# A change to a kernel

A Trainium2 kernel in raw Bass. Each change is traced through the code before it is run; then its result is given, and at the end why.

## The inputs

From the reference program:

~~~python
kernel_name = 'mk_vit_tower_d2_tok_img256_r4_e4b103'
~~~

The reference program's inputs, by name, type and shape:

~~~text
x: float32 [4, 3, 224, 224]
L0_tok_ln1_g: float32 [192]
L0_tok_ln1_b: float32 [192]
L0_tok_W1: float32 [192, 64]
L0_tok_b1: float32 [64]
L0_tok_ln2_g: float32 [64]
L0_tok_ln2_b: float32 [64]
L0_tok_Wp1: float32 [64, 64]
L0_tok_bp1: float32 [64]
L0_tok_lnp_g: float32 [64]
L0_tok_lnp_b: float32 [64]
L0_tok_Wp2: float32 [64, 64]
L0_tok_bp2: float32 [64]
L0_attn_wq: float32 [64, 64]
L0_attn_wk: float32 [64, 64]
L0_attn_wv: float32 [64, 64]
L0_attn_wa: float32 [64, 128]
L0_attn_wg: float32 [64, 64]
L0_attn_wo: float32 [64, 64]
L0_attn_gn_weight: float32 [64]
L0_attn_gn_bias: float32 [64]
L0_attn_bias: float32 [64]
L0_ffn_sW1: float32 [64, 64]
L0_ffn_sb1: float32 [64]
L0_ffn_sW2: float32 [64, 128]
L0_ffn_sb2: float32 [128]
L0_ffn_sW3: float32 [128, 64]
L0_ffn_sb3: float32 [64]
L0_ffn_eW1: float32 [4, 64, 128]
L0_ffn_eb1: float32 [4, 128]
L0_ffn_eW2: float32 [4, 128, 64]
L0_ffn_eb2: float32 [4, 64]
L0_ffn_eW3: float32 [4, 64, 64]
L0_ffn_eb3: float32 [4, 64]
L0_ffn_gW: float32 [64, 4]
L0_ffn_gb: float32 [4]
L1_attn_Q: float32 [8, 32, 64]
L1_attn_K: float32 [8, 32, 64]
L1_attn_VO: float32 [8, 64, 64]
L1_ffn_router_w: float32 [8, 64]
L1_ffn_w1: float32 [8, 64, 64]
L1_ffn_b1: float32 [8, 64]
L1_ffn_w2: float32 [8, 64, 64]
L1_ffn_b2: float32 [8, 64]
~~~

## The kernel

This version passes the check below. Parts that the changes do not touch are left out, as marked.

~~~python
from contextlib import ExitStack
import numpy as np
import concourse.bass as bass
from concourse import mybir
from concourse.alu_op_type import AluOpType as ALU
F32 = mybir.dt.float32
F32R = mybir.dt.float32r
ACT = mybir.ActivationFunctionType
AX = mybir.AxisListType
B, C, IMG, PS = 4, 3, 224, 8
NP = IMG // PS
TOK = NP * NP
HALF = TOK // 2
HCOL = NP // 2
D = 64
FEAT = C * PS * PS
KF = FEAT // 2
REP = 3
# ... lines 19 to 21 left out
REST = HALF % T
OROWS = D + REST
HEADS, R = 8, 32
# ... lines 25 to 35 left out
OJ, OC = 2, HCOL // 2
GROUPS = 7
class Tally:
    def __init__(self, start=0):
        self.n, self.reg = start, 0
    def one(self):
        self.n += 1
        return 1
# ... lines 44 to 48 left out
    before = {t: t.n for t in per}
# ... lines 50 to 57 left out
TABLE_A = [("ident", 128), ("w1_t", FEAT), ("c64", D), ("ln1_g", 2), ("ln1_b", 2), ("b1", 1),
           ("wp1_t", 128), ("wp2_t", 128), ("wo_t", 128), ("wp2", 128),
           ("wg", 128), ("wo", 128), ("sw1", 128), ("ew1", E0 * 128), ("ew2", E0 * D),
           ("ew3", E0 // 2 * D), ("sw2", 2 * 128), ("sw3", D), ("gw", R), ("eb3", 128),
           ("sel0", E0 * 128), ("gb", 2 * E0), ("idx0", E0),
           ("qk", 2 * 2 * 2 * 128), ("vo", HEADS * D), ("fold", D), ("e63", 1),
           ("ln2_g", 1), ("ln2_b", 1), ("bp1", 1),
           ("lnp_g", 1), ("lnp_b", 1), ("bp2", 1), ("gn_w", 1), ("gn_b", 1), ("abias", 1),
           ("sb1", 1), ("eb1", E0), ("sb2", 1), ("eb2", E0 // 2), ("sb3", 1)]
TABLE_B = [("ident", 128), ("center", 128), ("mean", 128), ("router", R), ("mw1", PAIRS * 128),
           ("mw2", PAIRS * D), ("mb2", 128), ("sel1", E1 * 128), ("idx1", E1), ("mb1", PAIRS)]
def columns(table):
    at, out = 0, {}
    for name, n in table:
        out[name] = (at, at + n)
        at += n
    return out, at
COLS_A, WIDTH_A = columns(TABLE_A)
EARLY_A = COLS_A["wp1_t"][0]
COLS_B, WIDTH_B = columns(TABLE_B)
def build(nc, x, table_a, table_b, out):
    ctx = ExitStack()
    with ctx:
        def sem(name):
            return ctx.enter_context(nc.semaphore(name))
        def sb(stack, name, shape, dt=F32):
            return stack.enter_context(nc.sbuf_tensor(name, shape, dt))
        wb = sb(ctx, "wb", [128, WIDTH_B])
        H = sb(ctx, "H", [128, B, HALF])
        xhat = sb(ctx, "xhat", [128, B, HALF])
        eps = sb(ctx, "eps", [128, 1])
        means = sb(ctx, "means", [128, R])
        spread = sb(ctx, "spread", [128, 128])
        VB = sb(ctx, "VB", [128, HEADS, 2 * D + 2])
# ... lines 92 to 94 left out
        mhl = sb(ctx, "mhl", [T, 2 * NT], F32R)
        mT = sb(ctx, "mT", [2 * NT, T], F32R)
        reg1 = ExitStack()
        state = sb(reg1, "state", [128, B, HALF])
        act = sb(reg1, "act", [128, B, HALF])
        sel0r = sb(reg1, "sel0r", [96, E0 // 2, 2, 128], F32R)
        eb3r = sb(reg1, "eb3r", [96, 2, 128], F32R)
# ... lines 102 to 107 stand in the diff
        biasc = sb(reg1, "biasc", [128, 3])
        ycol = sb(reg1, "ycol", [128, 1])
        patches = ExitStack()
        X = sb(patches, "X", [T, C, PS, IMG])
        xn = sb(patches, "xn", [T, 2, 4, FEAT])
        xT = sb(patches, "xT", [KF, 2, 2, 4 * T])
# ... lines 114 to 118 left out
        h1 = sb(reg1, "h1", [128, E0, 2, HALF])
        h2 = sb(reg1, "h2", [128, E0 // 2, 2, HALF])
        s1 = sb(reg1, "s1", [128, HALF])
        s2 = sb(reg1, "s2", [128, 2, HALF])
        gate0 = Gate(lambda n, shape, dt=F32: sb(reg1, n, shape, dt), E0)
        wT0 = sb(reg1, "wT0", [96, HALF], F32R)
        reg1.close()
        reg1 = ExitStack()
        QKH = sb(reg1, "QKH", [128, 2, B * 2, TOK], F32R)
        QKL = sb(reg1, "QKL", [128, 2, B * 2, TOK], F32R)
# ... lines 129 to 146 left out
        reg1.close()
        reg1 = ExitStack()
        sqm = sb(reg1, "sqm", [128, B, HALF])
        rsm = sb(reg1, "rsm", [128, HALF])
        wT1 = sb(reg1, "wT1", [96, B, HALF], F32R)
        mb2r = sb(reg1, "mb2r", [96, 2, 128], F32R)
        sel1r = sb(reg1, "sel1r", [96, PAIRS, 2, 128], F32R)
        gate1 = Gate(lambda n, shape, dt=F32: sb(reg1, n, shape, dt), E1)
        HX = sb(reg1, "HX", [128, B, HALF])
        g1 = sb(reg1, "g1", [128, B, PAIRS, 2, HALF])
        Y = sb(reg1, "Y", [128, B, HALF])
        OT = sb(reg1, "OT", [OJ * NP, B, 2, OC * D])
        reg1.close()
        P = ctx.enter_context(nc.psum_tensor("P", [128, 8, 512], F32))
        def bank(n, w=HALF):
            return P[:, n, 0:w]
        def A(name, rows=128):
            lo, hi = COLS_A[name]
            return wa[0:rows, lo:hi]
        def Bt(name, rows=128):
            lo, hi = COLS_B[name]
            return wb[0:rows, lo:hi]
        def col(name, n=0, rows=128):
            lo = COLS_A[name][0] + n
            return wa[0:rows, lo:lo + 1]
        def square_buf(S):
            return sqm if S == 5 else sq
        def rstd_buf(S):
            return rsm if S == 5 else rs
        TOK2, POOL3, GATE, MOE0, ATT, MOE1 = range(6)
        pixels_in, wa_in, wb_in = sem("pixels_in"), sem("wa_in"), sem("wb_in")
        xf_in = [sem(f"xf_in{b}") for b in range(B)]
        vec_step, act_step = sem("vec_step"), sem("act_step")
        pair_full, pair_done, turned_full, turned_done = sem("pair_full"), sem("pair_done"), sem("turned_full"), sem("turned_done")
        gate_full, gate_used, base_ready = sem("gate_full"), sem("gate_used"), sem("base_ready")
        out_full, out_done = sem("out_full"), sem("out_done")
        w1_full, w1_ready, wp1_full, wp1_ready = sem("w1_full"), sem("w1_ready"), sem("wp1_full"), sem("wp1_ready")
        eps_set, woy_ready, sel0_ready, sel1_ready = sem("eps_set"), sem("woy_ready"), sem("sel0_ready"), sem("sel1_ready")
# ... lines 185 to 190 stand in the diff
        main_full, silu_ready, h0_ready = sem("main_full"), sem("silu_ready"), sem("h0_ready")
        h_ready = sem("h_ready")
        rows_cleared = sem("rows_cleared")
        logits_out, logits_turned = sem("logits_out"), sem("logits_turned")
        logits_full, expo_in, expo_out, gates_ready = (sem("logits_full"), sem("expo_in"), sem("expo_out"),
                                                       sem("gates_ready"))
        hid_full, hid_done = sem("hid_full"), sem("hid_done")
        wbc_full, wbc_done, moe_full = sem("wbc_full"), sem("wbc_done"), sem("moe_full")
        qk_full, qk_hi, qk_lo = sem("qk_full"), sem("qk_hi"), sem("qk_lo")
        qk_raw, pool_hi, qk_split = sem("qk_raw"), sem("pool_hi"), sem("qk_split")
        xv_full, xv_done, ones_set = sem("xv_full"), sem("xv_done"), sem("ones_set")
        slot_in = [sem(f"slot_in{s}") for s in range(4)]
        value_in = [sem(f"value_in{s}") for s in range(4)]
        mrow_in = [sem(f"mrow_in{s}") for s in range(4)]
        max_full, max_done, mhl_ready = sem("max_full"), sem("max_done"), sem("mhl_ready")
        turn_full, turn_done = sem("turn_full"), sem("turn_done")
        st_full, exp_done, av_done, ctx_done = sem("st_full"), sem("exp_done"), sem("av_done"), sem("ctx_done")
        proj_full, proj_done = sem("proj_full"), sem("proj_done")
        added, summed, join_full = sem("added"), sem("summed"), sem("join_full")
        stored = [sem(f"stored{b}") for b in range(B)]
# ... lines 211 to 252 left out
        def half_in_loop(s, u, c):
            return HEAD_HALVES * s + 2 * u + c
        def last_in_bank(j):
            return 2 if j < 2 else RING
        def wait_centred(engine, S, b):
            if S == TOK2:
# ... lines 259 to 268 stand in the diff
            return {TOK2: 3, MOE0: 0}.get(S, 4)
        def rstd_bank(S, b):
            return bank(4 + b if S == TOK2 else b) if S != MOE0 else rows_bank(S, b)
        def main_bank(S, b):
            return bank((4 if S == GATE else 0) + (b + 1) % B)
        LN, EXP, SILU = "natural_log", "exp_and_others", "silu_and_others"
        rows = out.rearrange("b (k i h j cd) d -> b i k h j (cd d)", k=REP, i=NP, h=2, j=OJ)
        def store(queue, b, j):
            queue.wait_ge(out_done, 2 * b + 2)
            for k in range(REP):
                queue.dma_start(rows[b, :, k, :, j, :], OT[j * NP:(j + 1) * NP, b, :, :]).then_inc(stored[b], 16)
        @block.sync
        def _(sync):
# ... lines 282 to 285 left out
            sync.dma_start(wa[:, EARLY_A:WIDTH_A], table_a[:, EARLY_A:WIDTH_A]).then_inc(wb_in, 16)
            sync.dma_start(wb[:, :], table_b).then_inc(wb_in, 16)
            def features_in(b):
                sync.wait_ge(normed, 4 * ATT + b + 1)
                for h in range(2):
                    sync.dma_start(XF[:, b, h * HALF:(h + 1) * HALF],
                                   xhat[h * D:(h + 1) * D, b, :]).then_inc(xf_in[b], 16)
            def fill_stacks(i, s):
                rows = slice(s * R, (s + 1) * R)
                for dst, src in ((Qs[0:R, s, :], QKH[rows, 0, i, :]), (Qs[R:2 * R, s, :], QKH[rows, 0, i, :]),
                                 (Qs[2 * R:3 * R, s, :], QKL[rows, 0, i, :]),
                                 (Ks[0:R, s, :], QKH[rows, 1, i, :]), (Ks[R:2 * R, s, :], QKL[rows, 1, i, :]),
                                 (Ks[2 * R:3 * R, s, :], QKH[rows, 1, i, :])):
                    sync.dma_start(dst.bitcast(F32), src.bitcast(F32)).then_inc(slot_in[s], 16)
            def fill_values(b, group, s):
                sync.dma_start(XVs[:, s, :], XV[:, b, :, :].rearrange("p t d -> p (t d)")).then_inc(value_in[s], 16)
                sync.dma_start(VBs[:, s, :], VB[:, group * 4 + s, :]).then_inc(value_in[s], 16)
# ... lines 303 to 307 left out
            sync.wait_ge(qk_lo, 4)
            fill_stacks(0, 0)
            features_in(1)
            fill_stacks(0, 1)
            features_in(2)
            features_in(3)
# ... lines 314 to 319 stand in the diff
                fill_values(0, 0, s)
            rows_to_stack(0, 1)
            def heads(i, b, group):
                for s in range(4):
                    sync.wait_ge(st_full, HEAD_HALVES * (4 * i + s + 1))
                    fill_stacks(i + 1, s)
# ... lines 326 to 342 left out
        def _(scalar):
            scalar.dma_start(wa[:, 0:EARLY_A], table_a[:, 0:EARLY_A]).then_inc(wa_in, 16)
            steps = Tally()
# ... lines 346 to 348 left out
            def turned_patches(g, p):
                scalar.wait_ge(turned, g + 1)
                for k in range(2):
                    nc.scalar.activation(xT[:, p, k, :], P[0:KF, 2 * p + k, 0:4 * T], ACT.Identity,
                                         bias=col("ln1_b", k, KF), scale=col("ln1_g", k, KF)).then_inc(xT_ready, 1)
            def tokens_out(g, p):
                scalar.wait_ge(patch_full, g + 1)
                nc.scalar.activation(
                    state.rearrange("p b (j i) -> p b j i", i=NP)[:, :, bass.ds(2 * g, 2), :].rearrange("p b j i -> p j b i"),
                    P[:, 4 + p, 0:2 * T].rearrange("p (j i b) -> p j b i", j=2, b=B), ACT.Identity,
                    bias=b1c[:, :]).then_inc(t0_done, 1)
            nc.scalar.preload_act_table_set("sqrt_and_others")
# ... lines 361 to 367 left out
                deviations(g + 1, 1 - p)
                turned_patches(g, p)
                tokens_out(g - 1, 1 - p)
            def two(i):
                cycle(2 * i + 1, 1)
                cycle(2 * i + 2, 0)
# ... lines 374 to 386 stand in the diff
                nc.scalar.preload_act_table_set(EXP)
                scalar.wait_ge(act_step, steps.now())
                nc.scalar.activation(rstd_buf(S)[:, :], rstd_buf(S)[:, :], ACT.Exp, scale=-0.5).then_inc(rstd_ready, 1)
            norm(TOK2)
            norm(POOL3)
            nc.scalar.preload_act_table_set(SILU)
            for b in range(B):
                scalar.wait_ge(normed, 4 * POOL3 + b + 1)
                nc.scalar.activation(act[:, b, :], xhat[:, b, :], ACT.Silu, bias=col("lnp_b"), scale=col("lnp_g"))\
                  .then_inc(silu_ready, 1)
            norm(GATE)
            nc.scalar.preload_act_table_set(SILU)
            for b in range(B):
                scalar.wait_ge(main_full, 2 * B + b + 1)
                nc.scalar.activation(state[:, b, :], bank(b), ACT.Silu).then_inc(silu_ready, 1)
            norm(MOE0)
            def exponents(n):
                scalar.wait_ge(expo_in, n + 1)
                if n == 0:
                    nc.scalar.activation(gate0.ex, gate0.dif, ACT.Exp).then_inc(expo_out, 1)
                elif n == 1:
                    nc.scalar.activation(gate0.e21, gate0.d21, ACT.Exp).then_inc(expo_out, 1)
                else:
                    nc.scalar.activation(gate0.e21, gate0.d21, ACT.Tanh, scale=-0.5).then_inc(expo_out, 1)
            def hidden(key, dst, func, bias=None, rows=128, width=HALF):
                k = HID[key]
                scalar.wait_ge(hid_full, k + 1)
                nc.scalar.activation(dst, P[0:rows, k % 4, 0:width], func, **({} if bias is None else dict(bias=bias)))\
                  .then_inc(hid_done, 1)
            for b in range(B + 1):
                c = b - 1
                if b >= 1:
                    if c >= 1:
                        scalar.wait_ge(moe_full, c)
                    for p in range(E0 // 2):
                        for h in range(2):
                            hidden(("l2", c, p, h), h2[:, p, h, :], ACT.Relu, col("eb2", p))
                            if (c, p, h) == (0, 0, 1):
                                exponents(2)
                    for h in range(2):
                        hidden(("s2", c, h), s2[:, h, :], ACT.Relu, col("sb2"))
                if b < B:
                    hidden(("s1", b), s1[:, :], ACT.Relu, col("sb1"))
                for e in range(E0):
                    if e == ROWS_AT and b >= 1:
                        hidden(("wT", c), wT0[:, :], ACT.Copy, rows=96)
                    if b < B:
                        for h in range(2):
                            hidden(("l1", b, e, h), h1[:, e, h, :], ACT.Relu, col("eb1", e))
# ... lines 436 to 444 left out
            def project_raw(b, n):
                q, g = QK_ORDER[n]
                m = 4 * (b - 1) + n
                for h in range(2):
                    scalar.wait_ge(qk_full, 8 * b + 2 * n + h + 1)
                    nc.scalar.activation(QKL[:, q, 2 * b + g, h * HALF:(h + 1) * HALF].bitcast(F32),
                                         bank(LATER_RING[m % 2][h]), ACT.Copy).then_inc(qk_raw, 1)
# ... lines 452 to 461 left out
            def max_rows(i, s, place):
                n, at = place
                scalar.wait_ge(turn_full, 4 * i + s + 1)
                nc.scalar.activation(mT[:, :], P[0:2 * NT, n, at:at + T], ACT.Copy).then_inc(turn_done, 1)
            for j in range(LEAD):
                if j == 8:
                    max_rows(0, 0, FIRST_ROWS)
                if j in BETWEEN:
                    kind, *at = BETWEEN[j]
                    if kind == "qk":
                        project_raw(*at)
                    else:
                        values_out(*at)
# ... lines 475 to 479 left out
            def context_out(n, first):
# ... lines 481 to 483 left out
                nc.scalar.activation(CT[:, :], bank(6), ACT.Copy).then_inc(ctx_done, 1)
# ... lines 485 to 496 left out
            norm(MOE1)
            nc.scalar.preload_act_table_set("gelu_and_others")
            def gelu(m):
                scalar.wait_ge(pair_full, m + 1)
                n = hidden_pair(m)
                nc.scalar.activation(g1[:, m // PAIRS, m % PAIRS, :, :], P[:, n:n + 2, 0:HALF], ACT.Gelu,
                                     bias=Bt("mb1")[:, m % PAIRS:m % PAIRS + 1]).then_inc(pair_done, 1)
# ... lines 504 to 511 left out
                scalar.wait_ge(out_full, 2 * b + part + 1)
                nc.scalar.activation(OT[:, b, :, :].rearrange("p h (c d) -> p h c d", d=D)[:, :, c0:c1, :],
                                     P[0:OJ * NP, part, 0:(c1 - c0) * 128].rearrange("p (c h d) -> p h c d", h=2, d=D),
                                     ACT.Copy).then_inc(out_done, 1)
            for b in range(B):
                for part in range(2):
                    rows_out_of(b, part)
# ... lines 519 to 524 stand in the diff
                        k = 8 * (b - 1) + 2 * n + h
                        cols = (slice(None), q, 2 * b + g, slice(h * HALF, (h + 1) * HALF))
                        pool.wait_ge(qk_raw, k + 1)
                        nc.gpsimd.tensor_copy(QKH[cols], QKL[cols].bitcast(F32)).then_inc(pool_hi, 1)
                        pool.wait_ge(pool_hi, k + 1)
                        nc.gpsimd.tensor_tensor(QKL[cols], QKL[cols].bitcast(F32), QKH[cols].bitcast(F32), ALU.subtract)\
                          .then_inc(qk_split, 1)
            def add_head(b, h):
                pool.wait_ge(proj_done, HEADS * b + h + 1)
                if h == 0:
                    nc.gpsimd.tensor_copy(OUT[:, b, :], part[:, 0, :]).then_inc(added, 1)
                else:
                    pool.wait_ge(added, HEADS * b + h)
                    nc.gpsimd.tensor_tensor(OUT[:, b, :], OUT[:, b, :], part[:, h % HG % 3, :], ALU.add).then_inc(added, 1)
            for n in range(NH - 1):
                add_head(n // HEADS, n % HEADS)
            pool.wait_ge(join_full, 1)
            nc.gpsimd.memset(gate1.wsp[:, :, :].bitcast(F32), 0.0).then_inc(rows_cleared, 1)
            for b in range(B):
                pool.wait_ge(normed, 4 * MOE1 + b + 1)
                nc.gpsimd.tensor_tensor(HX[:, b, :], H[:, b, :], xhat[:, b, :], ALU.add).then_inc(base_ready, 1)
        @block.tensor
        def _(pe):
            def mm(dst, lhsT, rhs, start=True, stop=True, **more):
                return nc.tensor.matmul(dst, lhsT, rhs, start=start, stop=stop, **more)
            pe.wait_ge(wa_in, 16)
            w1_t = A("w1_t", D)
            for k in range(2):
                mm(P[0:KF, 7, k * D:(k + 1) * D], w1_t[:, k * KF:(k + 1) * KF], A("c64", D))
            for h in range(2):
                last = mm(P[h * D:(h + 1) * D, 7, FEAT:FEAT + 1], A("c64", D), A("b1", D))
            last.then_inc(w1_full, 1)
            def turn(g, p):
                pe.wait_ge(xn_ready, g + 1)
                for q in range(4):
                    for k in range(2):
                        last = nc.tensor.transpose(P[0:KF, 2 * p + k, q * T:(q + 1) * T], xn[:, p, q, k * KF:(k + 1) * KF],
                                                   A("ident", T)[:, 0:T])
# ... lines 563 to 575 left out
                turn(2 * i + 2, 0)
                project(2 * i + 1, 1)
            repeat(pe, 0, 3, {}, two)
            project(6, 0)
            def norm(S, source=None, count=None, meanwhile=None):
                if source is not None:
                    for b in range(B):
# ... lines 583 to 589 stand in the diff
                    for b in range(B):
                        meanwhile(b)
                pe.wait_ge(rstd_ready, S + 1)
                for b in range(B):
                    if S != TOK2:
                        pe.wait_ge(copied, B * (S - POOL3) + b + 1)
# ... lines 596 to 619 stand in the diff
            def token_rows(b):
                if b == B - 1:
                    pe.wait_ge(act_step, GATE + 1)
                mm(main_bank(GATE, b), A("wp2"), act[:, b, :]).then_inc(main_full, 1)
# ... lines 624 to 636 stand in the diff
                mm(main_bank(MOE0, b), woy[:, :], state[:, b, :]).then_inc(main_full, 1)
            norm(MOE0, meanwhile=gated_rows)
            def logits(weights, S):
                for b in range(B):
                    pe.wait_ge(normed, 4 * S + b + 1)
                    last = mm(P[b * R:(b + 1) * R, 4, 0:HALF], weights, xhat[:, b, :])
                last.then_inc(logits_full, 1)
            def turn_logits(gate, n):
                pe.wait_ge(logits_out, n)
                for ct in range(NGT):
                    last = nc.tensor.transpose(P[0:GT, 4, ct * 128:(ct + 1) * 128], gate.lt[:, ct * GT:(ct + 1) * GT], Bt("ident"))
                last.then_inc(logits_turned, 1)
            def bank_of(key, first):
# ... lines 650 to 653 left out
                elif k < size:
                    pe.wait_ge(h_ready, B)
                return n
            def gate_rows(n, wsp, b, full):
                for ct in range(NGT):
                    last = nc.tensor.transpose(P[0:96, n, ct * GT:(ct + 1) * GT], wsp[:, ct * B + b, :].bitcast(F32),
                                               Bt("ident", GT)[:, 0:GT])
                last.then_inc(full, 1)
            ew2 = A("ew2").rearrange("p (e n) -> p e n", e=E0)
            ew3 = A("ew3").rearrange("p (e n) -> p e n", e=E0 // 2)
            sw2 = A("sw2").rearrange("p (h n) -> p h n", h=2)
            ew1 = A("ew1").rearrange("p (e n) -> p e n", e=E0)
            def shared_first(b):
                mm(bank(bank_of(("s1", b), 0)), A("sw1"), xhat[:, b, :]).then_inc(hid_full, 1)
            def first_layer(b, amid=None):
                for e in range(E0):
                    if e == ROWS_AT and amid is not None:
                        amid()
                    for h in range(2):
                        n, rows = bank_of(("l1", b, e, h), 0), slice(h * D, (h + 1) * D)
                        mm(bank(n), ew1[rows, e, :], xhat[rows, b, :]).then_inc(hid_full, 1)
# ... lines 675 to 681 left out
            def rows_of(b):
                if b == 0:
                    pe.wait_ge(gates_ready, 1)
                gate_rows(bank_of(("wT", b), 0), gate0.wsp, b, hid_full)
            def broadcast_gate(sel, rows, n):
                if n >= 2:
                    pe.wait_ge(wbc_done, n - 1)
                mm(bank(WBC_BANKS[n % 2]), sel, rows).then_inc(wbc_full, 1)
            logits(A("gw"), MOE0)
            shared_first(0)
            turn_logits(gate0, 1)
            first_layer(0)
            second_layer(0, 0)
            for b in range(B):
                second_layer(b, 1)
                pe.wait_ge(hid_done, HID["s1", b] + 1)
                for h in range(2):
                    rows = slice(h * D, (h + 1) * D)
                    mm(bank(bank_of(("s2", b, h), 0)), sw2[rows, h, :], s1[rows, :]).then_inc(hid_full, 1)
                if b + 1 < B:
                    shared_first(b + 1)
                    first_layer(b + 1, lambda: rows_of(b))
                else:
# ... lines 705 to 711 stand in the diff
                    pe.wait_ge(h_ready, B + b)
                for part in range(2):
                    mm(bank(7), eb3r[:, part, :], wT0[:, :], part == 0, False, skip_group_check=True)
                for h in range(2):
                    mm(P[h * D:(h + 1) * D, 7, 0:HALF], A("sw3"), s2[:, h, :], False, False, skip_group_check=True)
                for m in range(2, E0):
# ... lines 718 to 726 left out
            norm(ATT, h_ready, lambda b: B + b + 1)
            qk = A("qk").rearrange("p (q g h n) -> p q g h n", q=2, g=2, h=2)
            def project_pair(b, n):
                q, g = QK_ORDER[n]
                m = 4 * (b - 1) + n
                for h in range(2):
# ... lines 733 to 742 left out
                    rows = slice(h * D, (h + 1) * D)
                    mm(bank(banks[h]), qk[rows, q, g, h, :], xhat[rows, b, :]).then_inc(qk_full, 1)
            def turn_values(b):
# ... lines 746 to 752 left out
                for t in range(NT):
                    last = nc.tensor.transpose(P[0:T, XV_BANK, t * D:(t + 1) * D], XF[:, b, t * T:(t + 1) * T],
                                               Bt("ident", D)[:, 0:D])
                last.then_inc(xv_full, 1)
            pe.wait_ge(normed, 4 * ATT + 1)
            for n in range(4):
                project_pair(0, n)
            pe.wait_ge(normed, 4 * ATT + B)
# ... lines 761 to 774 left out
            def max_turn(i, s, place):
                n, at = place
                pe.wait_ge(mhl_ready, 4 * i + s + 1)
                nc.tensor.transpose(P[0:2 * NT, n, at:at + T], mhl[:, :].bitcast(F32), Bt("ident", T)[:, 0:T]).then_inc(turn_full, 1)
# ... lines 779 to 850 left out
            for b in range(B):
                if b < B - 1:
                    pe.wait_ge(added, HEADS * (b + 1))
# ... lines 854 to 859 left out
                for h in range(2):
                    own = slice(h * D, h * D + REST)
# ... lines 862 to 866 left out
            def hidden_layer(m):
                if m >= 2:
                    pe.wait_ge(pair_done, m - 1 if m <= 3 * PAIRS else m)
                for h in range(2):
                    rows = slice(h * D, (h + 1) * D)
# ... lines 872 to 935 left out
        def _(vector):
            steps = Tally()
            def own():
                vector.wait_ge(vec_step, steps.now())
            nc.vector.memset(eps[:, :], EPS).then_inc(eps_set, 1)
            nc.vector.memset(VB[:, :, :], 0.0).then_inc(vec_step, steps.one())
            nc.vector.memset(means[:, :], 0.0).then_inc(vec_step, steps.one())
# ... lines 943 to 946 left out
            def stats(g, p):
                for q in range(4):
                    nc.vector.bn_stats(bst[:, p, q, :], pixels(g, q)).then_inc(vec_step, steps.one())
# ... lines 950 to 953 left out
            def apply(g, p):
                vector.wait_ge(sd_ready, g + 1)
                nc.vector.reciprocal(ri[:, p, :], sd[:, p, :]).then_inc(vec_step, steps.one())
                own()
                for q in range(4):
                    last = nc.vector.tensor_scalar(xn[:, p, q, :].rearrange("p (r w) -> p r w", w=PS), pixels(g, q),
                                                   mv[:, p, q, 0:1], ri[:, p, q:q + 1], ALU.subtract, ALU.mult)
# ... lines 961 to 966 left out
            own()
# ... lines 968 to 977 left out
                cycle(2 * i + 2, 0)
            repeat(vector, 0, 2, {steps: 10}, two)
            cycle(5, 1)
            apply(6, 0)
            def split_weights(hi, lo, w):
                nc.vector.tensor_copy(hi, w).then_inc(vec_step, steps.one())
# ... lines 984 to 996 stand in the diff
                for b in range(B):
# ... lines 998 to 1037 stand in the diff
                    nc.vector.tensor_scalar(H[:, b, :], main_bank(GATE, b), col("bp2"), None, ALU.add).then_inc(h0_ready, 1)
            def gate_out():
                vector.wait_ge(h0_ready, B)
                for b in range(B):
                    vector.wait_ge(main_full, 3 * B + b + 1)
                    nc.vector.scalar_tensor_tensor(H[:, b, :], main_bank(MOE0, b), col("abias"), H[:, b, :], ALU.add, ALU.add)\
                      .then_inc(h_ready, 1)
            norm(GATE, tokenizer_out)
            norm(MOE0, gate_out)
            def tt(o, a, b_, op):
                nc.vector.tensor_tensor(o, a, b_, op).then_inc(vec_step, steps.one())
                own()
            def reduce(o, a, op):
                nc.vector.tensor_reduce(o, a, AX.X, op).then_inc(vec_step, steps.one())
                own()
            def copy_logits(gate, n):
                vector.wait_ge(logits_full, n)
                nc.vector.tensor_copy(gate.lt[:, :], bank(4)).then_inc(logits_out, 1)
            def gating():
                N, E = B * NGT * 2, E0
                gate, idx = gate0, A("idx0", GT).unsqueeze(1).broadcast_to([GT, N, E])
# ... lines 1059 to 1062 left out
                tt(gate.a.rearrange("p (n h) e -> p n (h e)", h=2), lg, A("gb", GT).unsqueeze(1).broadcast_to([GT, N // 2, 2 * E]), ALU.add)
# ... lines 1064 to 1066 left out
                nc.vector.scalar_tensor_tensor(gate.s1[:, :, :], gate.dif, 0.0, idx, ALU.is_equal, ALU.mult)                  .then_inc(vec_step, steps.one())
                own()
                reduce(gate.m[:, :], gate.s1[:, :, :], ALU.max)
                tt(gate.s1[:, :, :], gate.s1[:, :, :], over(gate.m), ALU.is_equal)
                nc.vector.scalar_tensor_tensor(gate.p[:, :, :], gate.s1[:, :, :], -1e30, gate.dif, ALU.mult, ALU.add)                  .then_inc(vec_step, steps.one())
                own()
# ... lines 1073 to 1076 left out
                reduce(gate.v1[:, :], gate.ex, ALU.add)
                nc.vector.reciprocal(gate.v1[:, :], gate.v1[:, :]).then_inc(vec_step, steps.one())
                own()
                vector.wait_ge(expo_out, 2)
                nc.vector.scalar_tensor_tensor(gate.d21, gate.e21, -1.0, gate.v1[:, :], ALU.add, ALU.mult).then_inc(expo_in, 1)
                tt(gate.s2[:, :, :], gate.s2[:, :, :], idx, ALU.mult)
                reduce(gate.m[:, :], gate.s2[:, :, :], ALU.max)
                tt(gate.s2[:, :, :], gate.s2[:, :, :], over(gate.m), ALU.is_equal)
                vector.wait_ge(expo_out, 3)
                nc.vector.tensor_scalar(gate.v1[:, :], gate.e21, 0.5, 0.5, ALU.mult, ALU.add).then_inc(vec_step, steps.one())
                nc.vector.tensor_scalar(gate.v2[:, :], gate.e21, -0.5, 0.5, ALU.mult, ALU.add).then_inc(vec_step, steps.one())
                own()
                tt(gate.s1[:, :, :], gate.s1[:, :, :], over(gate.v1), ALU.mult)
# ... lines 1090 to 1095 stand in the diff
                nc.vector.tensor_tensor(lo, w, hi.bitcast(F32), ALU.subtract).then_inc(gates_ready, 1)
            copy_logits(gate0, 1)
            gating()
            def times_gate(n, buf):
                vector.wait_ge(wbc_full, n + 1)
                nc.vector.tensor_tensor(buf, bank(WBC_BANKS[n % 2]), buf, ALU.mult).then_inc(wbc_done, 1)
            for b in range(B):
# ... lines 1103 to 1105 left out
                nc.vector.scalar_tensor_tensor(H[:, b, :], bank(7), col("sb3"), H[:, b, :], ALU.add, ALU.add)\
                  .then_inc(h_ready, 1)
            norm(ATT)
            for n, (q, g) in enumerate(QK_ORDER):
                for h in range(2):
                    cols = (slice(None), q, g, slice(h * HALF, (h + 1) * HALF))
                    vector.wait_ge(qk_hi, 2 * n + h + 1)
                    nc.vector.tensor_tensor(QKL[cols], bank(FIRST_RING[n % 2][h]), QKH[cols].bitcast(F32), ALU.subtract)\
                      .then_inc(qk_lo, 1)
            def row_max(i, s, t, c, n):
                vector.wait_ge(max_full, HEAD_HALVES * (4 * i + s) + 2 * t + c + 1)
                nc.vector.tensor_reduce(mx[:, s % 2, c, t:t + 1], bank(n)[0:T, :], AX.X, ALU.max)\
                  .then_inc(max_done, 1)
            def minus_max(i, s, turns):
                vector.wait_ge(max_done, 14 * (4 * i + s) + 14)
                nc.vector.tensor_tensor(mxf[:, :], mx[:, s % 2, 0, :], mx[:, s % 2, 1, :], ALU.max).then_inc(vec_step, steps.one())
                own()
                if not (isinstance(turns, int) and turns == 0):
                    vector.wait_ge(turn_full, turns)
                nc.vector.tensor_scalar(mhl[:, 0:NT], mxf[:, :], -1.0, None, ALU.mult).then_inc(vec_step, steps.one())
                own()
                nc.vector.scalar_tensor_tensor(mhl[:, NT:2 * NT], mxf[:, :], -1.0, mhl[:, 0:NT].bitcast(F32),
                                               ALU.mult, ALU.subtract).then_inc(mhl_ready, 1)
            def divide(i, s, first=False):
                got = P[0:OROWS, OUT_BANK, 0:NT * (D + 1)].rearrange("p (t d) -> p t d", d=D + 1)
                vector.wait_ge(proj_full, 4 * i + s + 1)
                nc.vector.reciprocal(zi[:, :], got[:, :, D]).then_inc(vec_step, steps.one())
                own()
                if s == 3:
                    vector.wait_ge(added, 4 * i + 1)
                elif s == 0 and not first:
                    vector.wait_ge(added, 4 * i)
                nc.vector.tensor_tensor(part[:, s % 3, :].rearrange("p (t d) -> p t d", d=D), got[:, :, 0:D],
                                        zi[:, :].unsqueeze(2).broadcast_to([OROWS, NT, D]), ALU.mult).then_inc(proj_done, 1)
# ... lines 1140 to 1161 left out
            nc.vector.tensor_tensor(OUT[:, B - 1, :], OUT[:, B - 1, :], part[:, 0, :], ALU.add).then_inc(summed, 1)
            for b in range(B):
                vector.wait_ge(join_full, b + 1)
                nc.vector.tensor_tensor(H[:, b, :], bank(2 + b), H[:, b, :], ALU.add).then_inc(h_ready, 1)
            def operands():
                nc.vector.tensor_copy(sel1r[:, :, :, :], Bt("sel1", 96).rearrange("p (e h n) -> p e h n", e=PAIRS, h=2))\
                  .then_inc(sel1_ready, 1)
                split_weights(mb2r[:, 0, :], mb2r[:, 1, :], Bt("mb2", 96)).then_inc(sel1_ready, 1)
            norm(MOE1, operands)
            copy_logits(gate1, 2)
            def route():
# ... lines 1173 to 1178 left out
                nc.vector.tensor_copy(gate.p.rearrange("p (n h) e -> p n (h e)", h=2), lg).then_inc(vec_step, steps.one())
# ... lines 1180 to 1182 left out
                nc.vector.scalar_tensor_tensor(gate.s1[:, :, :], gate.p[:, :, :], 0.0, idx, ALU.is_equal, ALU.mult)\
                  .then_inc(vec_step, steps.one())
# ... lines 1185 to 1187 left out
                nc.vector.scalar_tensor_tensor(gate.p[:, :, :], gate.s1[:, :, :], -1e30, gate.p[:, :, :], ALU.mult, ALU.add)\
                  .then_inc(vec_step, steps.one())
# ... lines 1190 to 1197 left out
                nc.vector.tensor_scalar(gate.v1[:, :], gate.e21, 0.5, 0.5, ALU.mult, ALU.add).then_inc(vec_step, steps.one())
                nc.vector.tensor_scalar(gate.v2[:, :], gate.e21, -0.5, 0.5, ALU.mult, ALU.add).then_inc(vec_step, steps.one())
# ... lines 1200 to 1206 left out
                nc.vector.tensor_copy(hi, w).then_inc(vec_step, steps.one())
# ... lines 1208 to 1213 left out
            def block_sum(b):
# ... lines 1215 to 1217 left out
                nc.vector.tensor_tensor(Y[:, b, :].rearrange("p (c j i) -> p c j i", c=OC, j=OJ),
                                        bank(MOE1_BANKS[b % 2]).rearrange(order, c=OC, j=OJ),
                                        HX[:, b, :].rearrange(order, c=OC, j=OJ), ALU.add).then_inc(h_ready, 1)
            for m in range(B * PAIRS):
# ... lines 1222 to 1224 left out
                nc.vector.tensor_tensor(g1[:, b, p, :, :], P[:, n:n + 2, 0:HALF], g1[:, b, p, :, :], ALU.mult).then_inc(gate_used, 1)
# ... lines 1226 to 1238 left out
        self.wsp = tile(f"gate{E}_wsp", [GT, B * NGT, 96], F32R)
def kernel(**inputs):
# ... lines 1241 to 1287 left out
    fold = np.eye(D, dtype=np.float32)
# ... lines 1289 to 1312 left out
    table_b = table(COLS_B, WIDTH_B, common | {
        "router": padded(diag(moe1["router_w"].T)), "mw1": stacked(moe1["w1"].transpose(1, 0, 2)),
        "mw2": moe1["w2"].reshape(PAIRS, 128, D).transpose(1, 0, 2), "mb2": gate_biases(moe1["b2"]),
        "sel1": pair_selectors(E1), "idx1": np.tile(np.arange(E1, 0, -1, dtype=np.float32), (128, 1)),
# ... lines 1317 to 1324 left out
~~~

## The check

Each version is built for the chip and then run in the instruction-level simulator with its race detector on. The run must end, and the outputs must be finite and agree with the reference within bounds. A version can fail by a data race, a semaphore race, a deadlock, NaN or inf, wrong values, a read of memory that it has not written, or a refusal by the build. The simulator fills memory that was never written with NaN and refuses most reads of bytes that still belong to an earlier tile.

## Change 1, to the kernel above

~~~diff
--- before.py
+++ after.py
@@ -102,6 +102,7 @@
         woy = sb(reg1, "woy", [128, 128])
         w1c = sb(reg1, "w1c", [KF, 2, D])
         wp1c = sb(reg1, "wp1c", [128, 128])
+        wp1g = sb(reg1, "wp1g", [128, 128])
         wp2c = sb(reg1, "wp2c", [128, 128])
         woyc = sb(reg1, "woyc", [128, 128])
         b1c = sb(reg1, "b1c", [128, 1])
@@ -185,6 +186,7 @@
         stats_ready, sd_ready, xn_ready = sem("stats_ready"), sem("sd_ready"), sem("xn_ready")
         turned, xT_ready, patch_full, t0_done = sem("turned"), sem("xT_ready"), sem("patch_full"), sem("t0_done")
         vo_full, vb_ready = sem("vo_full"), sem("vb_ready")
+        bias_in, bias_full, rows0_cleared = sem("bias_in"), sem("bias_full"), sem("rows0_cleared")
         means_set, copied, rstd_full = sem("means_set"), sem("copied"), sem("rstd_full")
         centred, squared, var_full, rstd_ready, normed = (sem("centred"), sem("squared"), sem("var_full"),
                                                           sem("rstd_ready"), sem("normed"))
@@ -259,10 +261,14 @@
                 engine.wait_ge(t0_done, GROUPS)
             elif S == POOL3:
                 engine.wait_ge(main_full, b + 1)
+            elif S == MOE0:
+                engine.wait_ge(copied, B * (S - POOL3) + b + 1)
             else:
                 engine.wait_ge(centred, 4 * (S - GATE) + b + 1)
         def bias_of(S):
-            return biasc[:, S - POOL3:S - POOL3 + 1] if S in (POOL3, GATE, MOE0) else None
+            return biasc[:, S - POOL3:S - POOL3 + 1] if S in (POOL3, GATE) else None
+        def squared_by_vector(S):
+            return range(B // 2, B) if S == TOK2 else range(0)
         def rows_bank(S, b):
             return bank(4 + b if S == MOE0 else b)
         def var_bank(S):
@@ -314,6 +320,7 @@
             for s in range(2, 4):
                 fill_stacks(0, s)
             sync.wait_ge(xv_done, 1)
+            sync.wait_ge(vb_ready, 1)
             fill_values(0, 0, 0)
             rows_to_stack(0, 0)
             for s in range(1, 4):
@@ -374,13 +381,18 @@
             repeat(scalar, 0, 2, {}, two)
             cycle(5, 1)
             turned_patches(6, 0)
+            nc.scalar.preload_act_table_set(LN)
             tokens_out(5, 1)
             tokens_out(6, 0)
             def norm(S):
-                nc.scalar.preload_act_table_set(LN)
+                if S != TOK2:
+                    nc.scalar.preload_act_table_set(LN)
                 for b in range(B):
+                    if b in squared_by_vector(S):
+                        continue
                     wait_centred(scalar, S, b)
-                    nc.scalar.activation(square_buf(S)[:, b, :], state[:, b, :] if S == TOK2 else rows_bank(S, b), ACT.Square,
+                    rows = state[:, b, :] if S == TOK2 else xhat[:, b, :] if S == MOE0 else rows_bank(S, b)
+                    nc.scalar.activation(square_buf(S)[:, b, :], rows, ACT.Square,
                                          **({} if bias_of(S) is None else dict(bias=bias_of(S)))).then_inc(squared, 1)
                 scalar.wait_ge(var_full, S + 1)
                 nc.scalar.activation(rstd_buf(S)[:, :], bank(var_bank(S)), ACT.Ln, bias=eps[:, :]).then_inc(act_step, steps.one())
@@ -519,6 +531,8 @@
             store(scalar, B - 1, 1)
         @block.gpsimd
         def _(pool):
+            pool.wait_ge(t0_done, GROUPS)
+            nc.gpsimd.memset(gate0.wsp[:, :, :].bitcast(F32), 0.0).then_inc(rows0_cleared, 1)
             for b in range(1, B):
                 for n, (q, g) in enumerate(QK_ORDER):
                     for h in range(2):
@@ -583,7 +597,7 @@
                         pe.wait_ge(source, count(b))
                         mm(bank(b), Bt("center"), H[:, b, :]).then_inc(centred, 1)
                 for b in range(B):
-                    pe.wait_ge(squared, B * S + b + 1)
+                    pe.wait_ge(squared, B * S + (b + 1 if not len(squared_by_vector(S)) else B))
                     last = mm(P[b * R:(b + 1) * R, var_bank(S), 0:HALF], means[:, :], square_buf(S)[:, b, :])
                 last.then_inc(var_full, 1)
                 if meanwhile is not None:
@@ -596,24 +610,31 @@
                     rows = slice(b * R, (b + 1) * R)
                     mm(rstd_bank(S, b), spread[rows, :], rstd_buf(S)[rows, :]).then_inc(rstd_full, 1)
             pe.wait_ge(wb_in, 32)
-            for h in range(2):
-                last = mm(P[h * D:(h + 1) * D, 0, 0:HEADS * D], A("fold", D), A("vo", D))
-            last.then_inc(vo_full, 1)
-            mm(P[:, 1, 0:128], A("wp1_t"), Bt("center"))
-            mm(P[:, 2, 0:128], A("wp2_t"), Bt("center"))
-            mm(P[:, 2, 128:256], A("wo_t"), Bt("center"))
-            for n, name in enumerate(("bp1", "bp2", "abias")):
-                last = mm(P[:, 1, 128 + n:129 + n], Bt("center"), col(name))
-            last.then_inc(wp1_full, 1)
+            def weights(b):
+                if b == 0:
+                    mm(P[:, 1, 0:128], A("wp1_t"), Bt("center"))
+                    for n, name in enumerate(("bp1", "bp2", "abias")):
+                        last = mm(P[:, 1, 128 + n:129 + n], Bt("center"), col(name))
+                    last.then_inc(wp1_full, 1)
+                elif b == 1:
+                    mm(P[:, 2, 0:128], A("wp2_t"), Bt("center"))
+                    mm(P[:, 2, 128:256], A("wo_t"), Bt("center")).then_inc(wp1_full, 1)
+                elif b == 2:
+                    pe.wait_ge(bias_in, 1)
+                    mm(P[:, 0, 0:1], wp1c[:, :], col("ln2_b")).then_inc(bias_full, 1)
+            def folded(b):
+                if b == 0:
+                    for h in range(2):
+                        last = mm(P[h * D:(h + 1) * D, 5, 0:HEADS * D], A("fold", D), A("vo", D))
+                    last.then_inc(vo_full, 1)
             pe.wait_ge(means_set, 1)
-            norm(TOK2)
-            pe.wait_ge(vb_ready, 1)
+            norm(TOK2, meanwhile=weights)
             pe.wait_ge(wp1_ready, 1)
+            for b in range(B):
+                pe.wait_ge(normed, 4 * TOK2 + b + 1)
+                mm(bank(b), wp1g[:, :], xhat[:, b, :]).then_inc(main_full, 1)
             pe.wait_ge(woy_ready, 1)
-            for b in range(B):
-                pe.wait_ge(normed, 4 * TOK2 + b + 1)
-                mm(bank(b), wp1c[:, :], xhat[:, b, :]).then_inc(main_full, 1)
-            norm(POOL3)
+            norm(POOL3, meanwhile=folded)
             for b in range(B):
                 pe.wait_ge(silu_ready, b + 1)
                 mm(bank(b), wp2c[:, :], act[:, b, :]).then_inc(centred, 1)
@@ -624,13 +645,11 @@
             norm(GATE, meanwhile=token_rows)
             for b in range(B):
                 pe.wait_ge(normed, 4 * GATE + b + 1)
-                mm(bank(b), A("wg"), xhat[:, b, :]).then_inc(main_full, 1)
+                mm(bank(b), A("wg"), act[:, b, :]).then_inc(main_full, 1)
             pe.wait_ge(h0_ready, B)
             for b in range(B):
-                mm(bank(4 + b), Bt("center"), H[:, b, :], True, False)
-            for b in range(B):
                 pe.wait_ge(silu_ready, B + b + 1)
-                mm(bank(4 + b), woyc[:, :], state[:, b, :], False, True).then_inc(centred, 1)
+                mm(bank(4 + b), woyc[:, :], state[:, b, :]).then_inc(centred, 1)
             def gated_rows(b):
                 if b == B - 1:
                     pe.wait_ge(act_step, MOE0 + 1)
@@ -705,7 +724,7 @@
                     rows_of(b)
                 pe.wait_ge(hid_done, HID["wT", b] + 1)
                 if b == 0:
-                    pe.wait_ge(sel0_ready, 1)
+                    pe.wait_ge(sel0_ready, 2)
                 for m in range(2):
                     broadcast_gate(sel0r[:, 0, m, :], wT0[:, :], E0 * b + m)
                 if b >= 1:
@@ -984,13 +1003,21 @@
                 own()
                 return nc.vector.tensor_tensor(lo, w, hi.bitcast(F32), ALU.subtract)
             def norm(S, between=None):
+                for b in squared_by_vector(S):
+                    wait_centred(vector, S, b)
+                    nc.vector.tensor_tensor(square_buf(S)[:, b, :], state[:, b, :], state[:, b, :], ALU.mult).then_inc(squared, 1)
                 if S != TOK2:
                     for b in range(B):
-                        vector.wait_ge(squared, B * S + b + 1)
-                        if bias_of(S) is not None:
-                            ins = nc.vector.tensor_scalar(xhat[:, b, :], rows_bank(S, b), bias_of(S), None, ALU.add)
+                        if S == MOE0:
+                            vector.wait_ge(centred, 4 * (S - GATE) + b + 1)
+                            ins = nc.vector.scalar_tensor_tensor(xhat[:, b, :], rows_bank(S, b), biasc[:, 2:3], xhat[:, b, :],
+                                                                 ALU.add, ALU.add)
                         else:
-                            ins = nc.vector.tensor_copy(xhat[:, b, :], rows_bank(S, b))
+                            vector.wait_ge(squared, B * S + b + 1)
+                            if bias_of(S) is not None:
+                                ins = nc.vector.tensor_scalar(xhat[:, b, :], rows_bank(S, b), bias_of(S), None, ALU.add)
+                            else:
+                                ins = nc.vector.tensor_copy(xhat[:, b, :], rows_bank(S, b))
                         ins.then_inc(copied, 1)
                 if between is not None:
                     between()
@@ -998,40 +1025,40 @@
                     if S != TOK2:
                         vector.wait_ge(copied, B * (S - POOL3) + b + 1)
                     vector.wait_ge(rstd_full, B * S + b + 1)
-                    ins = nc.vector.tensor_tensor(xhat[:, b, :], (state if S == TOK2 else xhat)[:, b, :], rstd_bank(S, b), ALU.mult)
-                    if S == TOK2:
-                        ins.then_inc(vec_step, steps.one())
-                        own()
-                        ins = nc.vector.tensor_scalar(xhat[:, b, :], xhat[:, b, :], col("ln2_g"), col("ln2_b"), ALU.mult, ALU.add)
-                    ins.then_inc(normed, 1)
-            def first_operands():
-                vector.wait_ge(wb_in, 32)
-                own()
-                nc.vector.tensor_copy(means[:, 0:2], Bt("mean")[:, 0:128:D]).then_inc(vec_step, steps.one())
-                for h in range(2):
-                    last = nc.vector.tensor_copy(spread[h * D:(h + 1) * D, :], Bt("sel1", D)[:, 0:128])
-                last.then_inc(means_set, 1)
+                    nc.vector.tensor_tensor((act if S == GATE else xhat)[:, b, :], (state if S == TOK2 else xhat)[:, b, :],
+                                            rstd_bank(S, b), ALU.mult).then_inc(normed, 1)
+            def weights():
+                vector.wait_ge(wp1_full, 1)
+                nc.vector.tensor_copy(wp1c[:, :], P[:, 1, 0:128]).then_inc(bias_in, 1)
+                nc.vector.tensor_scalar(wp1g[:, :], P[:, 1, 0:128], col("ln2_g"), None, ALU.mult)
+                vector.wait_ge(wp1_full, 2)
+                nc.vector.tensor_copy(wp2c[:, :], P[:, 2, 0:128])
+                nc.vector.tensor_copy(biasc[:, :], P[:, 1, 128:131]).then_inc(vec_step, steps.one())
+                vector.wait_ge(bias_full, 1)
+                nc.vector.tensor_scalar(ycol[:, :], col("gn_w"), 0.0, col("gn_b"), ALU.mult, ALU.add).then_inc(vec_step, steps.one())
+                own()
+                nc.vector.tensor_tensor(biasc[:, 0:1], biasc[:, 0:1], P[:, 0, 0:1], ALU.add).then_inc(wp1_ready, 1)
+                nc.vector.tensor_scalar(woy[:, :], A("wo"), ycol[:, :], None, ALU.mult)
+                nc.vector.tensor_scalar(woyc[:, :], P[:, 2, 128:256], ycol[:, :], None, ALU.mult).then_inc(woy_ready, 1)
+            def later_operands():
                 vector.wait_ge(vo_full, 1)
                 for h in range(2):
                     part_ = slice(h * D, (h + 1) * D)
                     at = h * (D + 1)
-                    nc.vector.tensor_copy(VB[part_, :, at:at + D], P[part_, 0, 0:HEADS * D].rearrange("p (e d) -> p e d", d=D))
+                    nc.vector.tensor_copy(VB[part_, :, at:at + D], P[part_, 5, 0:HEADS * D].rearrange("p (e d) -> p e d", d=D))
                     last = nc.vector.tensor_copy(VB[part_, :, at + D], wa[part_, COLS_A["e63"][0]:COLS_A["e63"][1]].broadcast_to([D, HEADS]))
                 last.then_inc(vb_ready, 1)
-                vector.wait_ge(wp1_full, 1)
-                nc.vector.tensor_copy(wp1c[:, :], P[:, 1, 0:128])
-                nc.vector.tensor_copy(wp2c[:, :], P[:, 2, 0:128])
-                nc.vector.tensor_copy(biasc[:, :], P[:, 1, 128:131]).then_inc(wp1_ready, 1)
-                nc.vector.tensor_scalar(ycol[:, :], col("gn_w"), 0.0, col("gn_b"), ALU.mult, ALU.add).then_inc(vec_step, steps.one())
-                own()
-                nc.vector.tensor_scalar(woy[:, :], A("wo"), ycol[:, :], None, ALU.mult)
-                nc.vector.tensor_scalar(woyc[:, :], P[:, 2, 128:256], ycol[:, :], None, ALU.mult).then_inc(woy_ready, 1)
                 nc.vector.tensor_copy(sel0r[:, :, :, :], A("sel0", 96).rearrange("p (e h n) -> p e h n", e=E0 // 2, h=2))\
                   .then_inc(sel0_ready, 1)
-                nc.vector.memset(gate0.wsp[:, :, :].bitcast(F32), 0.0).then_inc(vec_step, steps.one())
-                split_weights(eb3r[:, 0, :], eb3r[:, 1, :], A("eb3", 96))
-            norm(TOK2, first_operands)
-            norm(POOL3)
+                split_weights(eb3r[:, 0, :], eb3r[:, 1, :], A("eb3", 96)).then_inc(sel0_ready, 1)
+            vector.wait_ge(wb_in, 32)
+            own()
+            nc.vector.tensor_copy(means[:, 0:2], Bt("mean")[:, 0:128:D]).then_inc(vec_step, steps.one())
+            for h in range(2):
+                last = nc.vector.tensor_copy(spread[h * D:(h + 1) * D, :], Bt("sel1", D)[:, 0:128])
+            last.then_inc(means_set, 1)
+            norm(TOK2, weights)
+            norm(POOL3, later_operands)
             def tokenizer_out():
                 for b in range(B):
                     vector.wait_ge(main_full, B + b + 1)
@@ -1090,6 +1117,7 @@
                 tt(gate.s2[:, :, :], gate.s2[:, :, :], over(gate.v2), ALU.mult)
                 tt(gate.p[:, :, :], gate.s1[:, :, :], gate.s2[:, :, :], ALU.add)
                 w = gate.p.rearrange("p (n h) e -> p n (h e)", h=2)
+                vector.wait_ge(rows0_cleared, 1)
                 hi, lo = gate.wsp[:, :, 0:2 * E], gate.wsp[:, :, 32:32 + 2 * E]
                 nc.vector.tensor_copy(hi, w).then_inc(vec_step, steps.one())
                 own()
~~~

### Trace

1. The hunks, in order.
- New SBUF tile `wp1g`; new semaphores `bias_in`, `bias_full`, `rows0_cleared`.
- `wait_centred` for MOE0 waits on `copied`; `bias_of` drops MOE0; `squared_by_vector(TOK2)` gives b = 2, 3.
- Sync waits on `vb_ready` before `fill_values`.
- Scalar: LN preload moved; TOK2 squares only b = 0, 1; MOE0 squares `xhat`.
- Pool: the memset of `gate0.wsp` moves here, after `t0_done`.
- PE: `squared` wait for TOK2 becomes 4; `weights` (banks 1, 2, 0) and `folded` (bank 5) become `meanwhile`; main matmul uses `wp1g`; `wg` reads `act`; the centring matmuls of `H` into banks 4..7 go; `sel0_ready` wait becomes 2.
- Vector: TOK2 squares; MOE0 adds bank, bias and old `xhat`; GATE result goes to `act`; `ln2` affine folded; `weights`, `later_operands`; wait on `rows0_cleared`.

2. `squared`. Can different increments meet one wait? In TOK2 scalar adds 2 and vector adds 2. PE waits `B * S + B` = 4 for every b, which needs all four. Vector has no `squared` wait in TOK2. POOL3 waits for 5..8 come from scalar alone, behind `main_full`, which follows PE's wait for 4. The count is unambiguous.

3. Vector prologue. `wait_ge(wb_in, 32)`, `means`, `spread`, `means_set` now precede the squares; PE waits `means_set` before `norm(TOK2)`. The vector squares wait `t0_done` >= GROUPS before reading `state`. No cycle arises here.

4. Vector `weights()`, line by line.
- a. wait `wp1_full` 1; copy `wp1c`, increments `bias_in`.
- b. `tensor_scalar(wp1g, P[:, 1, 0:128], ln2_g)`, no increment.
- c. wait `wp1_full` 2; copy `wp2c` from bank 2, no increment.
- d. copy `biasc` from `P[:, 1, 128:131]`, `vec_step`.
- e. wait `bias_full`; `ycol`, `vec_step`; `own()`.
- f. `biasc[:, 0:1] += P[:, 0, 0:1]`, increments `wp1_ready`.
- g. `woy`; h. `woyc` from `P[:, 2, 128:256]`, increments `woy_ready`.
Each has at most one PSUM tensor input. The read of `biasc` in f follows d through `own()`. PE writes bank 2 while a and b read bank 1, then bank 0 while c and d read banks 2 and 1: different banks. `wp1g` and `wp2c` precede f on the in-order vector queue, and PE waits `wp1_ready`.

5. Deadlock in `weights`. PE: b = 0, 1 need no wait, b = 2 waits `bias_in` (step a, needing `wp1_full` 1, already issued). Then `rstd_ready` comes from scalar, which needs only `var_full`. All waits can be met.

6. Bank 2 after `weights`. PE now runs `pe.wait_ge(wp1_ready, 1)`, the loop `wait_ge(normed, b + 1)`, `mm(bank(b), wp1g, xhat)`, and only then `pe.wait_ge(woy_ready, 1)`. Can the write of `bank(2)` (columns 0:392) overtake h's read of columns 128:256? The matmul for b = 2 waits `normed` >= 3. Those increments sit on vector `tensor_tensor` instructions issued after h, since `between()` runs before the final loop of `norm`. The Trainium skill, "PSUM — Partial Sum Buffer", states that the VectorE queue is strict FIFO and engine-attached increments fire on completion; h is three datapath instructions ahead and only reads the bank. The `normed` wait closes it. Bank 0 (read by f) is covered by `wp1_ready` directly, bank 1 likewise.

7. `folded` into bank 5 during POOL3. Earlier reader: TOK2 `rstd_bank` = 4 + b, bank 5 read by the vector op giving `normed` 2, which PE has waited on. POOL3 variance is bank 4, `rstd_bank` is banks 0..3. The next PE write of bank 5: `main_bank(GATE, 0)` = 4 + 1 = 5, in `token_rows`, after `silu_ready`, which follows `normed` 5..8, issued by vector after `later_operands`. Ordered by the same FIFO argument. `VB` was memset with `vec_step` and `own()` calls follow; sync waits `vb_ready`.

8. `sel0_ready` = 2: the `sel0r` copy and the returned subtract of `split_weights` each add 1; PE waits for 2 before using `sel0r` and `eb3r`.

9. GATE writes `act`. Readers of `act`: `wp2c` matmuls and `token_rows`. The vector write waits `rstd_full` 9..12, from matmuls issued after `meanwhile`. The Trainium skill, "TensorE: Matmul & The Clock Gate", states matmuls complete in program order, so those reads are done. The `wg` matmul waits `normed` 9..12. `xhat[:, b]` keeps the centred GATE rows plus `biasc[:, 1:2]`.

10. MOE0 values. Old bank: center·H + woyc·state, plus `biasc[:, 2:3]`. At that time H = wp2·act + bp2, so center·H = wp2c·act + centred bp2, which is what `xhat` now retains. New: bank + `biasc[:, 2:3]` + `xhat`. Equal. The `ln2` fold: `wp1g` scales partition k by `ln2_g`, the contraction index, and `wp1c`ᵀ·`ln2_b` joins `biasc[:, 0:1]`. Equal to the old affine.

11. MOE0 waits. `centred`: GATE 1..4, MOE0 4·1 + b + 1 = 5..8, as vector waits. `copied`: 4·(3 − 1) + b + 1 = 9..12, as scalar waits. Vector reads `xhat[:, b]`, written with `copied` 5..8, waited in GATE's final loop. Scalar squares `xhat[:, b]`; vector rewrites it after `rstd_full` 13..16, which follows `squared` 13..16 through PE. Banks 4 + b are overwritten by `rstd_bank` after the `copied` wait, and the first write to them follows `h0_ready`. The removed matmuls carried no waits. Scalar no longer reads banks 4..7.

12. Pool memset of `gate0.wsp`. `gate0` is allocated after the patch tiles, whose closing line is left out, so whether `wsp` lies over `X`, `xn` or `xT` is not shown. If it does: `t0_done` = 7 follows `patch_full`, hence all projections of `xT`, `turned_patches`, the transposes of `xn` and the vector reads of `X`. Whether it lies over `sq` is not shown either. Vector waits `rows0_cleared` before writing `hi`, `lo`; PE reads after `gates_ready`. The fp32 view of SBUF is legal on GpSimd. Later users of those bytes follow the gating chain.

13. Vector squares write `sq[:, 2:4]` after `t0_done`, so any overlap with patch tiles is ordered; both inputs start at partition 0. `wp1g` adds 512 bytes per partition; the total cannot be formed from the printed lines.

14. Weighing. Counts of `squared`, `copied`, `centred`, `wp1_full`, `sel0_ready` agree, the algebra is preserved, and each moved access has an ordering chain. The riskiest new access is `mm(bank(2), wp1g, ...)` against the `woyc` read, ahead of the `woy_ready` wait; `pe.wait_ge(normed, 4 * TOK2 + b + 1)` closes it. A race report there is the residual risk. The forecast is a pass.

Verdict before the run: it passes the check (chance of passing: 72 in 100).

### Result

The version passed the check. It also gave the right result on a Trainium2 chip.

## Why change 1 passed

A near version failed with a data race:

~~~text
PsumBankConflict: PSUM bank conflict (core 0): PE WRITE(P) and the earlier DVE READ(P) both use PSUM bank 1, partitions 0-31, and nothing orders them: the earlier instruction is DVE instruction #105 and engine PE is only synchronized with DVE instructions through #104.
Prior Instruction I-4120 : DVE TensorScalarPtr out=[dt.float32@wp1g_set:[[128, 128], [1, 128]]] in=[dt.float32@P_set+512:[[4096, 128], [1, 128]], dt.float32@wa_set+4786:[[4804, 128], [1, 1]]] op0=AluOpType.mult reverse0=False op1=AluOpType.bypass reverse1=False apply_transpose=False is_tensor_scalar_addr=False is_scalar_tensor_tensor=False is_tensor_tensor_scan=False negate_second_output=False 
[cut]
~~~

From that version to this one:

~~~diff
--- before.py
+++ after.py
@@ -622,5 +622,5 @@
                 elif b == 2:
                     pe.wait_ge(bias_in, 1)
-                    mm(P[:, 1, 131:132], wp1c[:, :], col("ln2_b")).then_inc(bias_full, 1)
+                    mm(P[:, 0, 0:1], wp1c[:, :], col("ln2_b")).then_inc(bias_full, 1)
             def folded(b):
                 if b == 0:
@@ -1034,9 +1034,9 @@
                 vector.wait_ge(wp1_full, 2)
                 nc.vector.tensor_copy(wp2c[:, :], P[:, 2, 0:128])
+                nc.vector.tensor_copy(biasc[:, :], P[:, 1, 128:131]).then_inc(vec_step, steps.one())
                 vector.wait_ge(bias_full, 1)
-                nc.vector.tensor_copy(biasc[:, :], P[:, 1, 128:131]).then_inc(vec_step, steps.one())
                 nc.vector.tensor_scalar(ycol[:, :], col("gn_w"), 0.0, col("gn_b"), ALU.mult, ALU.add).then_inc(vec_step, steps.one())
                 own()
-                nc.vector.tensor_tensor(biasc[:, 0:1], biasc[:, 0:1], P[:, 1, 131:132], ALU.add).then_inc(wp1_ready, 1)
+                nc.vector.tensor_tensor(biasc[:, 0:1], biasc[:, 0:1], P[:, 0, 0:1], ALU.add).then_inc(wp1_ready, 1)
                 nc.vector.tensor_scalar(woy[:, :], A("wo"), ycol[:, :], None, ALU.mult)
                 nc.vector.tensor_scalar(woyc[:, :], P[:, 2, 128:256], ycol[:, :], None, ALU.mult).then_inc(woy_ready, 1)
~~~

The weakest place is the new bias matmul in PE's `weights(2)`. It is released by `pe.wait_ge(bias_in, 1)` alone, and `bias_in` sits on the `wp1c` copy. The next vector instruction, `tensor_scalar(wp1g[:, :], P[:, 1, 0:128], col("ln2_g"), ...)`, still reads bank 1 and carries no increment.

The near version wrote `P[:, 1, 131:132]`. Its message names this pair: a PE write to bank 1 against the DVE read producing `wp1g` (I-4120, DVE #105), with PE synchronized only through #104, the `wp1c` copy directly before it, which carries `bias_in`. The columns are disjoint, 131 against 0:128, and that does not help. The Trainium skill, "PSUM — Partial Sum Buffer", states that two engines on one bank × quadrant collide whatever the addresses, raising an error and corrupting reads. The message and the page agree.

This version keeps the same wait and the same `wp1g` line, and is protected by the destination: `mm(P[:, 0, 0:1], wp1c[:, :], col("ln2_b"))`. The vector code reads banks 1 and 2 meanwhile and touches bank 0 only after `vector.wait_ge(bias_full, 1)`. The near version had to hold the `biasc` copy from bank 1 behind `bias_full`; with the write in bank 0 that copy can precede the wait. PE rewrites banks 0 and 1 only after `wp1_ready`.

The trace in hindsight. Step 4 decided it by placing the bias matmul in bank 0 while vector reads banks 1 and 2; it omitted that b (`wp1g`) can also overlap that write, the pair the near version broke.

Step 6 stands: h is three datapath instructions ahead of the one giving `normed` 3. 

Step 14 ranked the bank 2 matmul as riskiest; the pass shows `normed` suffices, and the near run points to bank 1. Steps 12 and 13 rested on left-out allocation lines; the pass shows that the moved memset of `gate0.wsp` raced with nothing and that `wp1g` fits.

To carry over. When a change adds a small matmul into PSUM released by a semaphore on one vector instruction, list the vector instructions after that increment and before the vector's own wait for the matmul, and check that none reads or writes the same bank × quadrant; disjoint columns do not separate them.
